# Four conditioned layers: ternary recurrence, softmax attention and MLPs, two batches

A Trainium2 kernel in raw Bass, and a series of changes to it. Each change is traced through the code, then its result is given.

Five instruction streams run four conditioned layers over two batches of 512 tokens, ordered by named semaphores. In each attention, q and k are split into bfloat16 pieces in `spl` and stacked by DMA into `QZ` and `KZ`; eight units of four heads then need row maxima before their scores. `schedule` interleaves the tensor engine's side work (maxima, `parts`, `out`, `proj`) through a ring of three PSUM banks, and the vector engine walks the same list in the same order. List `slots[j]` is issued before score iteration s = j, and unit u's first score, at s = 8u, waits for the DMA that writes its negated maxima into `QZ[MROW:MROW + 3]`. The number of maxima per unit, n, is 16 in the first attention and 11 in the causal one.

## The inputs

The reference program's inputs, by name, type and shape:

~~~text
x: float32 [2, 512, 128]
cond_1024: float32 [2, 128]
mask_BxS_bk0: bool [2, 512]
L0_cond_wi: float32 [128, 128]
L0_cond_ni: float32 [128]
L0_cond_wf: float32 [128, 128]
L0_cond_nf: float32 [128]
L0_cond_wg: float32 [128, 128]
L0_cond_ng: float32 [128]
L0_cond_wo: float32 [128, 128]
L0_cond_no_: float32 [128]
L0_cond_gn: float32 [128]
L0_cond_wm1: float32 [1024, 128]
L0_cond_nm1: float32 [128]
L0_cond_wm2: float32 [128, 512]
L0_cond_nm2: float32 [512]
L0_cond_wa0: float32 [128, 128]
L0_cond_na0: float32 [128]
L0_cond_wa1: float32 [1152, 128]
L0_cond_na1: float32 [128]
L0_cond_wa2: float32 [128, 576]
L0_cond_na2: float32 [576]
L0_cond_wa3: float32 [768, 128]
L0_cond_ba3: float32 [768]
L0_cond_na3: float32 [128]
L0_cond_wr: float32 [768]
L0_cond_wa4: float32 [768, 768]
L0_cond_ba4: float32 [768]
L0_cond_na4: float32 [768]
L1_cond_w_qkv: float32 [128, 384]
L1_cond_w_proj: float32 [128, 128]
L1_cond_b_proj: float32 [128]
L1_cond_w_fc1: float32 [128, 512]
L1_cond_b_fc1: float32 [512]
L1_cond_w_fc2: float32 [512, 128]
L1_cond_b_fc2: float32 [128]
L1_cond_w_ada: float32 [128, 768]
L1_cond_b_ada: float32 [768]
L2_cond_ada_w: float32 [128, 384]
L2_cond_ada_b: float32 [384]
L2_cond_ssm_w1: float32 [128, 128]
L2_cond_ssm_b1: float32 [128]
L2_cond_ssm_w2: float32 [128, 128]
L2_cond_ssm_b2: float32 [128]
L2_cond_bwd_w1: float32 [128, 128]
L2_cond_bwd_b1: float32 [128]
L2_cond_bwd_w2: float32 [128, 128]
L2_cond_bwd_b2: float32 [128]
L2_cond_ffada_w: float32 [128, 384]
L2_cond_ffada_b: float32 [384]
L2_cond_ff_w1: float32 [128, 256]
L2_cond_ff_b1: float32 [256]
L2_cond_ff_w2: float32 [256, 128]
L2_cond_ff_b2: float32 [128]
L3_cond_Wqkv: float32 [128, 384]
L3_cond_Wproj: float32 [128, 128]
L3_cond_bproj: float32 [128]
L3_cond_W1: float32 [128, 512]
L3_cond_b1: float32 [512]
L3_cond_W2: float32 [512, 128]
L3_cond_b2: float32 [128]
L3_cond_g1: float32 [128]
L3_cond_be1: float32 [128]
L3_cond_g2: float32 [128]
L3_cond_be2: float32 [128]
L3_cond_Wada: float32 [128, 768]
L3_cond_bada: float32 [768]
~~~

## The kernel

This version passes the check below. Parts that the changes do not touch are left out, as marked.

~~~python
import concourse.bass as bass
from concourse import mybir
from contextlib import ExitStack
F32, BF16, U8 = mybir.dt.float32, mybir.dt.bfloat16, mybir.dt.uint8
ACT = mybir.ActivationFunctionType
ALU = mybir.AluOpType
AX = mybir.AxisListType
B, S, D = 2, 512, 128
TB = S // 128
NH, HD = 16, D // 16
HG = 4
ADA = 576
ADC = 5
OUT6 = 6 * D
MAGIC = 12582912.0
SCALE = float(HD) ** -0.5
NEG = -1.0e30
PIECES = (0, 0, 0, 1, 1, 2)
PIECES_K = (0, 1, 2, 0, 1, 0)
KROWS = HD * len(PIECES)
MROW = 96
WA_N = (D, 2 * ADA, ADC * D, OUT6, 6 * OUT6)
WA_AT = (0, D, D + 2 * ADA, D + 2 * ADA + ADC * D, D + 2 * ADA + ADC * D + OUT6)
# ... lines 24 to 28 left out
ROWA = {"na0": 0, "na1": 128, "na2": 256, "na3": 832, "ba3": 960, "wr": 1728, "ba4": 2496, "na4": 3264}
ROWA_N = 4032
ATT_W = {"ada": 0, "qkv": 768, "proj": 1152, "fc1": 1280, "fc2": 1792}
ATT_WN = 2304
L2_W = {"ada": 0, "w1": 768, "w2": 1024, "f1": 1280, "f2": 1536}
L2_WN = 1792
COL = {"ada1": 0, "ada2": 4, "ada3": 8, "b1_1": 12, "b1_2a": 16, "b1_2f": 18, "b1_3": 20, "g1": 24, "be1": 25, "g2": 26, "be2": 27, "c": 28}
COL_N = 30
ROWG_N = 13 * D
def build(nc, x_in, out, wa_in, w0_in, w1_in, w2_in, w3_in, row0_in, rowa_in, rowg_in, col_in, mask_in, c_in, ident_in,
          cmask_in, inv_in, sel_in, fill_in):
    with ExitStack() as ctx:
        def sb(name, shape, dt=F32):
            return ctx.enter_context(nc.sbuf_tensor(name, shape, dt))
        sems = {}
        def sem(name):
            if name not in sems:
                sems[name] = ctx.enter_context(nc.semaphore(name))
            return sems[name]
# ... lines 48 to 51 left out
        QZ = big[:, 0:NH * B * S].rearrange("p (b h t) -> p h b t", h=NH, b=B)
        KZ = big[:, NH * B * S:].rearrange("p (b h t) -> p h b t", h=NH, b=B)
# ... lines 54 to 80 left out
        PS = [ctx.enter_context(nc.psum_tensor(f"ps{i}", [128, 512], F32)) for i in range(2)]
        E = [ctx.enter_context(nc.psum_tensor(f"pe{i}", [128, 2, 512], F32)) for i in range(2)]
        PS += [E[0][:, 0, :], E[0][:, 1, :], E[1][:, 0, :], E[1][:, 1, :]]
        PS += [ctx.enter_context(nc.psum_tensor(f"ps{i}", [128, 512], F32)) for i in range(6, 8)]
# ... lines 85 to 116 left out
        def gated_w(n, b, c):
            w, at = WG0[n] if b == 0 else (wg1, WG1_AT[n])
            return w[:, at + c * D:at + (c + 1) * D]
        def gate_bias(n, b):
            return gbc[:, n // 2, b, n % 2]
        spl = tern[:, 0:6 * B * S].rearrange("p (k i b t) -> p k i b t", k=2, i=3, b=B)
        resid = tern[:, 6 * B * S:6 * B * S + 4 * S].bitcast(F32).rearrange("p (k t) -> p k t", k=2)
        V = [scr[:, 4096 + 2048 * b:6144 + 2048 * b].rearrange("p (t h e) -> p t h e", t=TB, h=NH) for b in range(B)]
        P = scr[:, 0:2 * HG * S].rearrange("p (i h t) -> p i h t", i=2, h=HG)
# ... lines 126 to 128 left out
        nmr = sb("nmr", [128, 16])
        nmp = sb("nmp", [48, 2, 128], BF16)
        oT = scr[:, 8192:9216].rearrange("p (k t) -> p k t", k=2)
        rec = sb("rec", [128, 2, TB, HG])
        o_tok = xn[:, :, :].rearrange("p t (h e) -> p t h e", h=NH)
        onesrow = cmask[0:3, 0, :]
        block = ctx.enter_context(nc.Block())
        def chained(eng, name):
            count = [0]
            def link(ins):
                count[0] += 1
                ins.then_inc(sem(name), 1)
                eng.wait_ge(sem(name), count[0])
            return link
        def tiles(b):
            return range(TB * b, TB * b + TB)
        def bt(b):
            return slice(TB * b, TB * b + TB)
        def wide(ap, n=TB):
            return ap.rearrange("p (o k) -> p o k", o=1).broadcast_to([128, n, ap.shape[1]])
        def per_token(ap, k=D):
            return ap.rearrange("p (t o) -> p t o", o=1).broadcast_to([128, ap.shape[1], k])
        def bank3(i):
            return bank[i].rearrange("p (t d) -> p t d", d=D)
        PARTS = ([(4, wa_f, WA_AT[4] + i * 1152, 1152, WA_AT[4] + i * 1152) for i in range(4)]
                 + [(5 + j, w0_f, W0_AT[j], W0_N[j], NWA + W0_AT[j]) for j in range(6)])
        LAYERS = {1: (w1, ATT_W), 2: (w2, L2_W), 3: (w3, ATT_W)}
        NORMS = [(1, 0, 1e-5), (1, 2, 1e-5), (2, 0, 1e-6), (2, 2, 1e-6), (3, 0, 1e-5), (3, 2, 1e-5)]
        MLPS = {1: dict(w=w1, at=ATT_W["fc1"], n=4, bias=COL["b1_1"], func=ACT.Gelu),
                2: dict(w=w2, at=L2_W["w1"], n=2, bias=COL["b1_2a"], func=ACT.Gelu),
                3: dict(w=w2, at=L2_W["f1"], n=2, bias=COL["b1_2f"], func=ACT.Gelu_apprx_tanh),
                5: dict(w=w3, at=ATT_W["fc1"], n=4, bias=COL["b1_3"], func=ACT.Gelu)}
        SEQ = ((0, "att", 1), (1, "mlp", 1), (2, "mlp", 2), (3, "mlp", 3), (4, "att", 3), (5, "mlp", 5))
        def max_steps(causal):
            steps = []
            for qt in range(TB):
                w = 128 * (qt + 1) if causal else S
                hb = max(1, 512 // w) if causal else 1
                hb = 2 if hb == 3 else min(hb, HG)
                for h in range(0, HG, hb):
                    steps.append((qt, list(range(h, min(h + hb, HG))), w))
            return steps
        START = {10: "turn", 12: "qkv", 14: "split"}
        OUTSIDE = ("turn", "qkv", "split", "norm")
        LAG = 4
        EARLY = {38: "o_turn", 40: "proj", 42: "norm", 44: "n_turn"}
        MODULATED = 46
        TURNS = [(n, b) for n, _, _ in SEQ for b in range(B) if b or n not in (1, 5)]
        MLP_NO = {n: i for i, n in enumerate(MLPS)}
        TURN_BANK, QK_BANKS, V_BANKS = 4, (2, 3, 6, 2), (5, 3)
        RING = (0, 1, 7)
        def schedule(n):
            maxima = [("max", u, i) for u in range(8) for i in range(n)]
            at, slots = 0, [[]]
            def advance(to):
                nonlocal at
                while at < min(to, len(maxima)):
                    if at in START:
                        slots[-1].append((START[at], 1))
                    slots[-1].append(maxima[at])
                    at += 1
                    if at > n and at % n == LAG:
                        slots[-1].append(("parts", at // n - 1))
            ahead = n + 8
            advance(ahead)
            last = 8 * (len(maxima) - ahead) // n
            for s in range(64):
                slots.append([])
                advance(ahead + ((s + 1) * n + 7) // 8)
                if s == last + 1:
                    slots[-1].append(("parts", 7))
                if s >= 8 and s % 8 == 5:
                    slots[-1].append(("out", s // 8 - 1))
                if s in EARLY:
                    slots[-1].append((EARLY[s], 0))
            slots.append([("out", 7), ("o_turn", 1), ("proj", 1), ("norm", 1)])
            return slots
        def ring_place(n_max, item):
            ring_items = [x for slot in schedule(n_max) for x in slot if x[0] not in OUTSIDE]
            return ring_items.index(item)
        @block.sync
        def _(sp):
            def load(dst, src, name):
                sp.dma_start(dst, src).then_inc(sem(name), 16)
            load(crow[:], c_in, "ld_cond")
            load(rowa, rowa_in, "ld_cond")
# ... lines 215 to 224 left out
            load(w1[:], w1_in, "ld_w123")
            load(rowg[:], rowg_in.broadcast_to([128, ROWG_N]), "ld_w123")
            load(w2[:], w2_in, "ld_w123")
            load(w3[:], w3_in, "ld_w123")
            load(maskb[:], mask_in, "ld_w123")
            sp.wait_ge(sem("tern"), len(PARTS))
            sp.wait_ge(sem("params_rows"), 1)
            q_and_k = NH * B * S
            for at in (0, q_and_k):
                load(big[KROWS:MROW, at:at + q_and_k], fill_in[0:1, :].broadcast_to([MROW - KROWS, NH * B * S]), "filled")
            load(big[MROW:MROW + 3, q_and_k:], fill_in[1:2, :].broadcast_to([3, NH * B * S]), "filled")
            for a, (layer, causal) in enumerate(((1, False), (3, True))):
                def stack(b, i0, i1):
                    for i in range(i0, i1):
                        qk, j = i // len(PIECES), i % len(PIECES)
                        if j == 0:
                            sp.wait_ge(sem(f"a{a}_split"), 2 * b + qk + 1)
                        dst, piece = ((QZ, PIECES[j]), (KZ, PIECES_K[j]))[qk]
                        sp.dma_start(dst[HD * j:HD * j + HD, :, b, :],
                                     spl[:, qk, piece, b, :]).then_inc(sem(f"a{a}_stack{b}"), 16)
                n_dma = 2 * len(PIECES)
                stack(0, 0, n_dma)
                for u in range(2 * TB):
                    if 1 <= u <= 3:
                        stack(1, (u - 1) * n_dma // 3, u * n_dma // 3)
                    b, g = u // 4, u % 4
                    sp.wait_ge(sem(f"a{a}_nmp"), u + 1)
                    sp.dma_start(QZ[MROW:MROW + 3, HG * g:HG * g + HG, b, :], nmp[:, u % 2]).then_inc(sem(f"a{a}_mrow"), 16)
            for b in range(B):
                sp.wait_ge(sem("x_done"), b + 1)
                sp.dma_start(out[b].rearrange("(t p) d -> p t d", p=128), x_tok[:, bt(b)]).then_inc(sem("stored"), 16)
            sp.wait_ge(sem("stored"), 16 * B)
        @block.gpsimd
        def _(pool):
            link = chained(pool, "pool_chain")
            def inv_root(dst, src, wait, count, done, n):
                pool.wait_ge(sem(wait), count)
                nc.gpsimd.tensor_tensor(dst, src, half[0:src.shape[0], 0:n], ALU.pow).then_inc(sem(done), 1)
            link(nc.gpsimd.memset(half[:], -0.5))
            nc.gpsimd.memset(ones[:], 1.0).then_inc(sem("ones"), 1)
# ... lines 265 to 269 left out
            def root(stage, b):
                inv_root(rstd[:, bt(b)], var[:, bt(b)], stage, b + 1, stage + "_root", TB)
# ... lines 272 to 274 left out
            pool.wait_ge(sem("gates"), 3)
            for n, (w, at, k, layer, which) in enumerate((
                    (w1, ATT_W["proj"], 1, 0, 0), (w1, ATT_W["fc2"], 4, 0, 1), (w2, L2_W["w2"], 2, 1, 0),
                    (w2, L2_W["f2"], 2, 1, 1), (w3, ATT_W["proj"], 1, 2, 0), (w3, ATT_W["fc2"], 4, 2, 1))):
# ... lines 279 to 281 left out
                for b in (1, 0):
                    dst = wg1[:, WG1_AT[n]:WG1_AT[n] + k * D].rearrange("p (c d) -> p c d", c=k) if b else src
                    link(nc.gpsimd.tensor_tensor(dst, src, wide(gbc[:, layer, b, which], k), ALU.mult))
                    last = nc.gpsimd.tensor_tensor(gbc[:, layer, b, which], gbc[:, layer, b, which],
                                                   rowg[:, (6 + n) * D:(7 + n) * D], ALU.mult)
# ... lines 287 to 316 left out
            def n_root(n, b):
                inv_root(rstd[:, bt(b)], var[:, bt(b)], "n_var", B * n + b + 1, "n_root", TB)
# ... lines 319 to 350 left out
        def _(dve):
# ... lines 352 to 396 left out
            def norm_stats(b, eps, done):
                for t in tiles(b):
                    last = v.bn_stats(st6[:, t], x_tok[:, t])
                link(last)
                for t in tiles(b):
                    last = v.bn_aggr(mv[:, t], st6[:, t])
                link(last)
                v.tensor_scalar(var[:, bt(b)], mv[:, bt(b), 1], eps, None, ALU.add).then_inc(sem(done), 1)
            def normed(b, wait, count):
                dve.wait_ge(sem(wait), count)
                for t in tiles(b):
                    last = v.tensor_scalar(xn[:, t], x_tok[:, t], mv[:, t, 0:1], rstd[:, t:t + 1],
                                           ALU.subtract, ALU.mult)
                return last
            dve.wait_ge(sem("ld_cond"), 32)
            def row(name, n):
                return rowa[:, ROWA[name]:ROWA[name] + n]
            step = [0]
            def stats_rows(src, n, eps, fill, k):
                fill.pop(0)()
                dve.wait_ge(sem("c_ss"), k)
                v.tensor_scalar(cst[:, 1:2], cst[:, 0:1], 1.0 / n, eps, ALU.mult, ALU.add).then_inc(sem("c_ms"), 1)
                fill.pop(0)()
                dve.wait_ge(sem("c_root"), k)
# ... lines 421 to 443 left out
            def tern_wa(j, lo=0, n=None):
                return lambda: ternary(j, wa_f, WA_AT[j] + lo, n or WA_N[j], WA_AT[j] + lo)
            def nothing():
                pass
            def stats_x(b):
                def f():
                    if b == 0:
                        dve.wait_ge(sem("ld_x"), 16)
                    norm_stats(b, 1e-6, "ln_a")
                return f
            def normed_x(b):
                return lambda: link(normed(b, "ln_a_root", b + 1))
            def clip(i0, i1):
                def f():
                    for i in range(i0, i1):
                        _, w, at, n, _ = PARTS[i]
                        dve.wait_ge(sem("rounded"), i + 1)
                        v.tensor_scalar(w[:, at:at + n], w[:, at:at + n], MAGIC + 1.0, MAGIC - 1.0, ALU.min,
                                        ALU.max).then_inc(sem("clipped"), 1)
                return f
            def main_scales():
                dve.wait_ge(sem("ld_w0"), 16)
                weight_scales(2, 4, 11)
                dve.sem_inc(sem("wscales"), 1)
# ... lines 468 to 509 left out
            def mean_square(b, wait, src, n, eps, done):
                dve.wait_ge(sem(wait), b + 1)
                v.tensor_scalar(var[:, bt(b)], src, 1.0 / n, eps, ALU.mult, ALU.add).then_inc(sem(done), 1)
# ... lines 513 to 526 left out
            def amax(b, m, src):
                return v.tensor_reduce(q4[:, 0, m, bt(b)], src, AX.X, ALU.max, apply_absolute_value=True)
            def ints(b, m, wait, count, bk, done):
                dve.wait_ge(sem(wait), count)
                v.tensor_scalar(qT[:, m, b], bank[bk], MAGIC, None, ALU.subtract).then_inc(sem(done), 1)
# ... lines 532 to 540 left out
            def a_product(b, m):
                name = ("ni", "nf", "ng")[m]
                link(v.tensor_tensor(vq[m][:, bt(b)], mx[:, bt(b)], wide(row0[:, ROW0[name]:ROW0[name] + D]), ALU.mult))
                link(amax(b, m, vq[m][:, bt(b)]))
            def a_factors(b):
                dve.wait_ge(sem("ms_a_root"), b + 1)
                factors(b, slice(0, 3), slice(WI, WI + 3), rstd[:, bt(b)], "fac_a")
            def a_ints(b, m):
                ints(b, m, "qm_aT", 3 * b + m + 1, 4 * b + (0, 2, 0)[m], "qT_a")
            def a_dequantised(b):
                dve.wait_ge(sem("y_a"), b + 1)
                for m, bk in enumerate((1, 3, 2)):
                    last = v.tensor_tensor(vq[m][:, bt(b)], bank3(4 * b + bk), per_token(q4[:, 4, m, bt(b)]), ALU.mult)
                last.then_inc(sem("yd_a"), 1)
            def scan_input(b):
                dve.wait_ge(sem("sig_a"), b + 1)
                link(v.tensor_tensor(vq[0][:, bt(b)], vq[0][:, bt(b)], sg[0][:, bt(b)], ALU.mult))
                v.tensor_tensor(vq[0][:, bt(b)], vq[0][:, bt(b)], sg[1][:, bt(b)], ALU.mult).then_inc(sem("iv"), 1)
            def scan(b):
                dve.wait_ge(sem("fT"), b + 1)
                v.tensor_tensor_scan(oT[:, b], hT[:, b], bank[4 * b], 0.0, ALU.mult, ALU.add).then_inc(sem("scan"), 1)
            def gated_scan(b):
                dve.wait_ge(sem("o_tok"), b + 1)
                dve.wait_ge(sem("gg"), b + 1)
                v.tensor_tensor(vq[0][:, bt(b)], bank3(4 * b + 3), vq[2][:, bt(b)], ALU.mult).then_inc(sem("u_a"), 1)
            def o_product(b):
                dve.wait_ge(sem("u_a"), b + 1)
                link(v.tensor_tensor(vq[1][:, bt(b)], vq[0][:, bt(b)], wide(row0[:, ROW0["no"]:ROW0["no"] + D]), ALU.mult))
                amax(b, 0, vq[1][:, bt(b)])
# ... lines 570 to 577 left out
            def o_factors(b):
                s = bt(b)
                dve.wait_ge(sem("ms_u_root"), b + 1)
                link(v.tensor_tensor(rr[:, 1, s], rr[:, 1, s], rstd[:, s], ALU.mult))
                factors(b, 0, WO, rr[:, 1, s], "fac_o")
            def o_residual(b):
                link(gated_add(b, 0, "y_o", 4 * b + 1, 2 * D))
                norm_stats(b, 1e-6, "ln_b")
            def b_product(b):
                dve.wait_ge(sem("mx_b"), b + 1)
                link(v.tensor_tensor(xn[:, bt(b)], mx[:, bt(b)], wide(row0[:, ROW0["nm1"]:ROW0["nm1"] + D]), ALU.mult))
                link(amax(b, 0, xn[:, bt(b)]))
            def b_factors(b):
                dve.wait_ge(sem("ms_b_root"), b + 1)
                factors(b, 0, WM1, rstd[:, bt(b)], "fac_b")
            def hidden(t):
                dve.wait_ge(sem("h_sig"), t + 1)
                v.tensor_tensor(hu[:, t], bank[3 + 2 * (t % 2)], hv[:, t], ALU.mult).then_inc(sem("hu"), 1)
            def hidden_max(t):
                dve.wait_ge(sem("hv"), t + 1)
                ins = v.tensor_reduce(q4[:, 0, 1, t:t + 1], hv[:, t], AX.X, ALU.max, apply_absolute_value=True)
                if t % TB == TB - 1:
                    link(ins)
# ... lines 601 to 607 left out
            def h_factors(b):
                s = bt(b)
                dve.wait_ge(sem("ms_h_root"), b + 1)
                link(v.tensor_tensor(rr[:, 2, s], q4[:, 4, 0, s], rstd[:, s], ALU.mult))
                factors(b, 1, WM2, rr[:, 2, s], "fac_h")
            def h_ints(t):
                dve.wait_ge(sem("hqT_ps"), t + 1)
                if t >= 2:
                    dve.wait_ge(sem("h_out"), t - 1)
                v.tensor_scalar(hqT[:, t % 2], bank[t % 2], MAGIC, None, ALU.subtract).then_inc(sem("hqT"), 1)
            def norm(n, b):
                norm_stats(b, NORMS[n][2], "n_var")
                n_normed(n, b)
            def h_residual(b):
                dve.wait_ge(sem("h_out"), TB * (b + 1))
                link(gated_add(b, 1, None, 6 + b, 5 * D))
                norm_stats(b, NORMS[0][2], "n_var")
            def n_normed(n, b):
                normed(b, "n_root", B * n + b + 1).then_inc(sem("n_xn"), 1)
            def split_qk(a, b, qk):
                k = 2 * b + qk
                dve.wait_ge(sem(f"a{a}_hi"), k + 1)
                v.tensor_tensor(resid[:, qk], bank[QK_BANKS[k]], spl[:, qk, 0, b], ALU.subtract).then_inc(sem(f"a{a}_r"), 1)
                dve.wait_ge(sem(f"a{a}_mid"), k + 1)
                v.tensor_tensor(spl[:, qk, 2, b], resid[:, qk], spl[:, qk, 1, b], ALU.subtract).then_inc(sem(f"a{a}_split"), 1)
            def values(a, b):
                dve.wait_ge(sem(f"a{a}_v"), b + 1)
                if a == 0 and b == 0:
                    dve.wait_ge(sem("v_ready"), 2)
                v.tensor_copy(V[b][:, :, :, 0:8].rearrange("p t h e -> p (t h) e"),
                              bank[V_BANKS[b]].rearrange("p (t e) -> p t e", e=8)).then_inc(sem(f"a{a}_vs"), 1)
            for b in range(B):
                modulated(b, None, 0, "mx_a")
            for b in range(B):
                mean_square(b, "ss_a", ssq[:, 0, bt(b)], D, 1e-8, "ms_a")
            for m in range(3):
                a_product(0, m)
            a_factors(0)
# ... lines 646 to 696 left out
            hidden_max(TB + 2)
            h_ints(2)
            hidden_max(TB + 3)
            h_mean_square(1)
            h_ints(3)
            h_factors(1)
            h_residual(0)
            h_ints(TB)
            h_ints(TB + 1)
            n_normed(0, 0)
            h_ints(TB + 2)
            h_ints(TB + 3)
            split_qk(0, 0, 0)
            split_qk(0, 0, 1)
            h_residual(1)
            n_normed(0, 1)
            for n, kind, layer in SEQ:
                if kind == "att":
                    a, causal = (0, False) if layer == 1 else (1, True)
                    if a == 1:
                        for qk in range(2):
                            split_qk(a, 0, qk)
                    values(a, 0)
                    steps = max_steps(causal)
                    ring = 0
                    for item, u, *step_ in (x for slot in schedule(len(steps)) for x in slot):
                        if item in OUTSIDE:
                            if item == "norm":
                                n_normed(n + 1, u)
                            elif item == "split":
                                for qk in range(2):
                                    split_qk(a, u, qk)
                                values(a, u)
                            continue
                        src = bank[RING[ring % len(RING)]]
                        ring += 1
                        if item == "n_turn":
                            continue
                        dve.wait_ge(sem(f"a{a}_ring"), ring)
                        if item == "max":
                            qt, hs, w = steps[step_[0]]
                            if u >= 2 and step_[0] == 0:
                                dve.wait_ge(sem(f"a{a}_nm3"), u - 1)
                            dst = nm[:, u % 2].rearrange("p (h t) -> p h t", t=TB)[:, hs[0]:hs[-1] + 1, qt]
                            v.tensor_reduce(dst, src[:, 0:w * len(hs)].rearrange("p (h w) -> p h w", w=w),
                                            AX.X, ALU.max, negate=True).then_inc(sem(f"a{a}_max"), 1)
                        elif item == "parts":
                            if u >= 2:
                                dve.wait_ge(sem(f"a{a}_mrow"), 16 * (u - 1))
                            v.tensor_copy(nmp[:, u % 2], src.bitcast(BF16)[0:48, 0:128]).then_inc(sem(f"a{a}_nmp"), 1)
                        elif item == "o_turn":
                            v.tensor_copy(hT[:, u], src).then_inc(sem(f"a{a}_oTs"), 1)
                        elif item == "proj":
                            dve.wait_ge(sem("n_bias"), B * n + u + 1)
                            v.tensor_tensor(x_tok[:, bt(u)], x_tok[:, bt(u)], src.rearrange("p (t d) -> p t d", d=D),
                                            ALU.add).then_inc(sem(f"a{a}_x"), 1)
                            dve.wait_ge(sem(f"a{a}_x"), u + 1)
                            norm_stats(u, NORMS[n + 1][2], "n_var")
                        else:
                            b, g = u // 4, u % 4
                            src = src.rearrange("p (t h r) -> p t h r", t=TB, h=HG)
                            link(v.reciprocal(rec[:, u % 2], src[:, :, :, 8]))
                            v.tensor_tensor(o_tok[:, bt(b), HG * g:HG * g + HG, :], src[:, :, :, 0:8],
                                            rec[:, u % 2].rearrange("p t (h o) -> p t h o", o=1).broadcast_to([128, TB, HG, 8]),
                                            ALU.mult).then_inc(sem(f"a{a}_otok"), 1)
                else:
                    for b in range(B):
                        dve.wait_ge(sem("n_y"), B * MLP_NO[n] + b + 1)
                        dve.wait_ge(sem("n_bias"), B * n + b + 1)
                        if n == 2:
                            for i, t in enumerate(tiles(b)):
                                last = v.scalar_tensor_tensor(x_tok[:, t], bank[6 + b][:, i * D:(i + 1) * D],
                                                              maskf[:, t:t + 1], x_tok[:, t], ALU.mult, ALU.add)
# ... lines 770 to 774 left out
                        else:
                            norm(n + 1, b)
        @block.scalar
        def _(act):
# ... lines 779 to 784 left out
            def squares(count, n):
                act.wait_ge(sem("c_src"), count)
                s_.activation(junk[0:2, 0:n] if n <= 512 else jrow[:, 0:n], cs[:, 0:n], ACT.Square,
                              accum_out=cst[:, 0:1]).then_inc(sem("c_ss"), 1)
                act.wait_ge(sem("c_ss"), count)
            jrow = pbc[0:2, 0, :]
            def magnitudes(j, src, to, n):
                return s_.activation(tern[:, to:to + n], src[:, 0:n], ACT.Abs, accum_out=absum[:, j:j + 1])
            def rounded(i):
                j, w, at, n, _ = PARTS[i]
                src = w[:, at:at + n]
                s_.activation(src, src, ACT.Identity, bias=magic[:, 0:1], scale=wsc[:, j:j + 1]).then_inc(sem("rounded"), 1)
            def ternaries(i0, i1):
                for i in range(i0, i1):
                    _, w, at, n, to = PARTS[i]
                    act.wait_ge(sem("clipped"), i + 1)
                    s_.activation(tern[:, to:to + n], w[:, at:at + n], ACT.Identity,
                                  bias=magic[:, 1:2]).then_inc(sem("tern"), 1)
# ... lines 803 to 809 left out
            part = WA_N[4] // 2
            for i, j in enumerate((4, 11)):
                magnitudes(j, wa_f[:, WA_AT[4] + i * part:], WA_AT[4] + i * part, part)
            act.wait_ge(sem("c_gate"), 1)
# ... lines 814 to 835 left out
            def table(func):
                s_.activation(warm[:], ones[:, 0:1], func)
            def row_squares(b, wait, src, k, done):
                act.wait_ge(sem(wait), b + 1)
                for i, t in enumerate(tiles(b)):
                    last = s_.activation(junk[:, i * D:(i + 1) * D], src(b, i, t), ACT.Square, accum_out=ssq[:, k, t:t + 1])
                last.then_inc(sem(done), 1)
                act.wait_ge(sem(done), b + 1)
            def quantise(b, wait, count, src, m, dst, done):
                act.wait_ge(sem(wait), count)
                for t in tiles(b):
                    last = s_.activation(dst[:, t], src[:, t], ACT.Identity, bias=magic[:, 0:1], scale=q4[:, 3, m, t:t + 1])
                last.then_inc(sem(done), 1)
            for b in range(B):
# ... lines 850 to 876 left out
            def gate(t):
                act.wait_ge(sem("h_ps"), t + 1)
                s_.activation(hv[:, t], bank[2 + 2 * (t % 2)], ACT.Silu, scale=q4[:, 4, 0, t:t + 1]).then_inc(sem("h_sig"), 1)
            def hidden_squares(t):
                act.wait_ge(sem("hu"), t + 1)
                if t >= 1:
                    act.wait_ge(sem("ss_h"), t)
                s_.activation(junk[:, 0:512], hu[:, t], ACT.Square, accum_out=ssq[:, 3, t:t + 1]).then_inc(sem("ss_h"), 1)
            def quantised_hidden(t):
                act.wait_ge(sem("fac_h"), t // TB + 1)
                s_.activation(hv[:, t], hv[:, t], ACT.Identity, bias=magic[:, 0:1],
                              scale=q4[:, 3, 1, t:t + 1]).then_inc(sem("qm_h"), 1)
# ... lines 889 to 901 left out
                    act.wait_ge(sem("gates"), 3)
                s_.activation(hT[:, b], src, ACT.Identity, bias=modc[:, l - 1, k, b:b + 1],
                              scale=modc[:, l - 1, k + 1, b:b + 1]).then_inc(sem("n_hT"), 1)
            for n, kind, layer in SEQ:
                if kind == "att":
                    a, causal = (0, False) if layer == 1 else (1, True)
                    for b in range(B):
                        modulate(n, b, bank[TURN_BANK], "n_T", TURNS.index((n, b)) + 1)
                        for qk in range(2):
                            i = 2 * b + qk
                            act.wait_ge(sem(f"a{a}_qk"), i + 1)
                            s_.copy(spl[:, qk, 0, b], bank[QK_BANKS[i]]).then_inc(sem(f"a{a}_hi"), 1)
                            act.wait_ge(sem(f"a{a}_r"), i + 1)
                            s_.copy(spl[:, qk, 1, b], resid[:, qk]).then_inc(sem(f"a{a}_mid"), 1)
                    def unit_out(u):
                        act.wait_ge(sem(f"a{a}_pv"), TB * (u + 1))
                        if u >= 2:
                            act.wait_ge(sem(f"a{a}_otok"), u - 1)
                        s_.copy(oT[:, u % 2], bank[6]).then_inc(sem(f"a{a}_pvs"), 1)
                    e = 0
                    table(ACT.Exp)
                    for u in range(8):
                        for kt in range(TB):
                            q0 = 128 * kt if causal else 0
                            for p in range(2):
                                if kt == 1 and p == 1 and u >= 1:
                                    unit_out(u - 1)
                                if e == MODULATED:
                                    r = ring_place(len(max_steps(causal)), ("n_turn", 0))
                                    modulate(n + 1, 0, bank[RING[r % len(RING)]], f"a{a}_ring", r + 1)
                                e += 1
                                act.wait_ge(sem(f"a{a}_sc"), e)
# ... lines 934 to 952 left out
        def _(pe):
# ... lines 954 to 958 left out
            def rows_product(k, n, wj, outs):
                nch = (n + 127) // 128
                pe.wait_ge(sem("c_q"), k)
                for c in range(nch):
                    m = min(128, n - 128 * c)
                    last = t_.transpose(bank[0][0:m, 2 * c:2 * c + 2], cq[:, 128 * c:128 * c + m], ident[0:2, 0:2])
                last.then_inc(sem("c_qT"), 1)
                pe.wait_ge(sem("c_qTs"), k)
                width = WA_N[wj] // nch if wj != 2 else D
                for bk, lo, m in outs:
                    for c in range(nch):
                        r = min(128, n - 128 * c)
                        at = WA_AT[wj] + c * width + lo
                        last = t_.matmul(bank[bk][0:2, 0:m], cqT[0:r, 2 * c:2 * c + 2], tern[0:r, at:at + m],
# ... lines 973 to 981 left out
            pe.wait_ge(sem("cT"), 1)
            for l, w in enumerate((w1, w2, w3)):
                for k, part in enumerate((0, 1, 3, 4)):
                    t_.matmul(bank[6][:, 8 * l + 2 * k:8 * l + 2 * k + 2], w[:, part * D:(part + 1) * D], cT[:],
                              start=True, stop=True)
                for b in range(B):
                    for k, part in enumerate((2, 5)):
                        last = t_.matmul(bank[(1, 4, 5)[l]][:, (2 * b + k) * D:(2 * b + k + 1) * D], cbc[:, b],
                                         w[:, part * D:(part + 1) * D], start=True, stop=True)
# ... lines 991 to 996 left out
            for b in range(B):
                t_.matmul(bank[4 * b], sel[:, b], cs[:, 2 * D:OUT6], start=True, stop=True).then_inc(sem("pbc_rest"), 1)
            def turn(bk, src, b, done=None):
                for i, t in enumerate(tiles(b)):
                    last = t_.transpose(bank[bk][:, i * D:(i + 1) * D], src[:, t], ident[:])
                if done:
                    last.then_inc(sem(done), 1)
            def product(bk, m, b, j):
                at = NWA + W0_AT[j - 5]
                for i in range(TB):
                    last = t_.matmul(bank[bk][:, i * D:(i + 1) * D], qT[:, m, b, i * D:(i + 1) * D], tern[:, at:at + D],
                                     start=True, stop=True)
                return last
            pe.wait_ge(sem("tern"), len(PARTS))
            for b in range(B):
                pe.wait_ge(sem("pbc_copied"), b + 1)
# ... lines 1013 to 1071 left out
            def attention_turn(n, b):
                pe.wait_ge(sem("n_xn"), B * n + b + 1)
                turn(TURN_BANK, xn, b, "n_T")
            def attention_products(n, b):
# ... lines 1076 to 1079 left out
                for qk in range(2):
                    if b == 1 and qk == 1:
                        pe.wait_ge(sem(f"a{a}_split"), 1)
                    t_.matmul(bank[QK_BANKS[2 * b + qk]], w[:, at + qk * D:at + (qk + 1) * D], hT[:, b],
                              start=True, stop=True).then_inc(sem(f"a{a}_qk"), 1)
                if b == 1:
                    pe.wait_ge(sem(f"a{a}_split"), 2)
                for i in range(TB):
                    last = t_.matmul(bank[V_BANKS[b]][:, i * D:(i + 1) * D], hT[:, b, i * D:(i + 1) * D],
# ... lines 1089 to 1105 left out
            for n, kind, layer in SEQ:
                if kind == "att":
# ... lines 1108 to 1115 left out
                    def consumed(r):
                        if kinds[r] == "n_turn":
                            pe.wait_ge(sem("n_hT"), B * (n + 1) + 1)
                            return
                        name = {"max": "max", "parts": "nmp", "out": "otok", "o_turn": "oTs", "proj": "x"}[kinds[r]]
                        pe.wait_ge(sem(f"a{a}_{name}"), kinds[:r + 1].count(kinds[r]))
                    def ring_item(item, u, i=0):
                        if item in OUTSIDE:
                            if item == "turn":
                                attention_turn(n, u)
                            elif item == "qkv":
                                attention_products(n, u)
                            return
                        b, g = u // 4, u % 4
                        r = len(kinds)
                        kinds.append(item)
                        if r >= len(RING):
                            consumed(r - len(RING))
                        dst = bank[RING[r % len(RING)]]
                        if item == "parts":
                            pe.wait_ge(sem(f"a{a}_nm3"), u + 1)
                            last = t_.transpose(dst.bitcast(BF16)[0:48, 0:128], nm3[:, u % 2].rearrange("p i k -> p (i k)"),
                                                cmask[:, 0])
                        elif item == "out":
                            pe.wait_ge(sem(f"a{a}_pvs"), u + 1)
                            for k in range(TB):
                                last = t_.transpose(dst[:, k * D:(k + 1) * D], oT[:, u % 2, k * D:(k + 1) * D], ident[:])
                        elif item in ("o_turn", "n_turn"):
                            if item == "o_turn":
                                pe.wait_ge(sem(f"a{a}_otok"), 4 * (u + 1))
                            else:
                                pe.wait_ge(sem("n_xn"), B * (n + 1) + u + 1)
                            for k, t in enumerate(tiles(u)):
                                last = t_.transpose(dst[:, k * D:(k + 1) * D], xn[:, t], ident[:])
                        elif item == "proj":
                            pe.wait_ge(sem(f"a{a}_oTs"), u + 1)
                            pe.wait_ge(sem("wg"), 6)
                            for k in range(TB):
                                last = t_.matmul(dst[:, k * D:(k + 1) * D], hT[:, u, k * D:(k + 1) * D],
                                                 gated_w(n, u, 0), start=True, stop=True)
                        else:
                            qt, hs, wd = steps[i]
                            if u == 4 and i == 0:
                                pe.wait_ge(sem(f"a{a}_split"), 4)
                                pe.wait_ge(sem(f"a{a}_stack1"), 16 * 2 * len(PIECES))
                            for k, h in enumerate(hs):
                                o = dst[:, k * wd:(k + 1) * wd]
                                last = t_.matmul(o, QZ[0:MROW, HG * g + h, b, qt * 128:(qt + 1) * 128],
                                                 KZ[0:MROW, HG * g + h, b, 0:wd], start=True, stop=not causal)
                                if causal:
                                    last = t_.matmul(o[:, wd - 128:wd], cmask[:, 0], cmask[:, 1], start=False, stop=True)
                        last.then_inc(sem(f"a{a}_ring"), 1)
                    def probs_out(u, kt):
# ... lines 1169 to 1171 left out
                        if kt == 0 and u >= 1:
                            pe.wait_ge(sem(f"a{a}_pvs"), u)
                        for h in range(HG):
                            last = t_.matmul(bank[6][32 * h:32 * h + 32, q0:S], V[b][:, kt, HG * g + h, :],
                                             P[:, kt % 2, h, q0:S], start=(kt == 0), stop=(kt == TB - 1),
                                             tile_position=(0, 32 * h))
                        last.then_inc(sem(f"a{a}_pv"), 1)
                    pe.wait_ge(sem(f"a{a}_stack0"), 16 * 2 * len(PIECES))
                    pe.wait_ge(sem("filled"), 16 * 3)
                    pe.wait_ge(sem("n_var"), B * n + 2)
                    for x in slots[0]:
                        ring_item(*x)
                    pe.wait_ge(sem(f"a{a}_split"), 4)
                    pe.wait_ge(sem(f"a{a}_vs"), 2)
                    for s in range(64):
                        u, kt, p = s // 8, s // 2 % 4, s % 2
                        b, g = u // 4, u % 4
                        q0 = 128 * kt if causal else 0
                        if kt == 0 and p == 0:
                            pe.wait_ge(sem(f"a{a}_mrow"), 16 * (u + 1))
                        if s >= 2:
                            pe.wait_ge(sem(f"a{a}_p"), s - 1)
                        for j in range(2):
                            h = HG * g + 2 * p + j
                            o = E[s % 2][:, j, q0:S]
                            last = t_.matmul(o, KZ[0:MROW + 3, h, b, kt * 128:(kt + 1) * 128],
                                             QZ[0:MROW + 3, h, b, q0:S], start=True, stop=not causal)
                            if causal:
                                last = t_.matmul(o[:, 0:128], cmask[:, 0], cmask[:, 2], start=False, stop=True)
                        last.then_inc(sem(f"a{a}_sc"), 1)
                        for x in slots[s + 1]:
                            ring_item(*x)
# ... lines 1204 to 1210 left out
                else:
                    m = MLPS[n]
                    for b in range(B):
                        if (n, b) in TURNS and b == 0:
                            pe.wait_ge(sem("n_xn"), B * n + 1)
                            turn(0, xn, 0, "n_T")
                        if (n, b) in TURNS:
                            pe.wait_ge(sem("n_hT"), B * n + b + 1)
                            for c in range(m["n"]):
                                mlp_in(n, b, c)
                        if b == 0:
                            pe.wait_ge(sem("n_xn"), B * n + 2)
                            turn(1, xn, 1, "n_T")
                        pe.wait_ge(sem(f"n{n}_hid"), m["n"] * (b + 1))
                        for i in range(TB):
# ... lines 1226 to 1229 left out
def kernel(**inputs):
# ... lines 1231 to 1235 left out
    def z(name):
        return g["L0_cond_" + name]
    def chunks(w, n):
        return w.reshape(n, 128, -1).transpose(1, 0, 2).reshape(128, -1)
# ... lines 1240 to 1243 left out
    def by_feature(w):
        qk = w[:, :2 * D].reshape(D, 2, NH, HD).transpose(0, 1, 3, 2).reshape(D, 2 * D)
        return np.concatenate([qk, w[:, 2 * D:]], 1)
    w1 = np.concatenate([g["L1_cond_w_ada"], by_feature(g["L1_cond_w_qkv"]), g["L1_cond_w_proj"], g["L1_cond_w_fc1"],
                         chunks(g["L1_cond_w_fc2"], 4)], 1)
# ... lines 1249 to 1269 left out
    arrays = {
# ... lines 1271 to 1274 left out
        "inv": np.tile(np.array([1.0 / k for k in numel], np.float32), (128, 1)), "sel": sel,
# ... lines 1276 to 1279 left out
    ap = {k: nc.dram_tensor("in_" + k, v.shape, mybir.dt.from_np(v.dtype), kind="ExternalInput").ap()
          for k, v in arrays.items()}
    out = nc.dram_tensor("out_x", (B, S, D), F32, kind="ExternalOutput").ap()
# ... lines 1283 to 1287 left out
~~~

## The check

Each version is built for the chip and then run in the instruction-level simulator with its race detector on. The run must end, and the outputs must be finite and agree with the reference within bounds. A version can fail by a data race (a PSUM bank conflict among them), a semaphore race, a deadlock, NaN or inf, wrong values, a read of memory that it has not written, or a refusal by the build. The simulator fills memory that was never written with NaN and refuses most reads of bytes that still belong to an earlier tile.

## Change 1, to the kernel above

~~~diff
--- before.py
+++ after.py
@@ -168,9 +168,9 @@
                 for h in range(0, HG, hb):
                     steps.append((qt, list(range(h, min(h + hb, HG))), w))
             return steps
-        START = {10: "turn", 12: "qkv", 14: "split"}
-        OUTSIDE = ("turn", "qkv", "split", "norm")
-        LAG = 4
+        START = {3: "turn", 6: "qkv", 9: "q_high", 10: "k_high", 11: "low"}
+        OUTSIDE = ("turn", "qkv", "q_high", "k_high", "low", "norm")
+        LAG = 2
         EARLY = {38: "o_turn", 40: "proj", 42: "norm", 44: "n_turn"}
         MODULATED = 46
         TURNS = [(n, b) for n, _, _ in SEQ for b in range(B) if b or n not in (1, 5)]
@@ -189,12 +189,13 @@
                     at += 1
                     if at > n and at % n == LAG:
                         slots[-1].append(("parts", at // n - 1))
-            ahead = n + 8
-            advance(ahead)
+            ahead = n + n // 2
+            first = n + 4
+            advance(min(first, ahead))
             last = 8 * (len(maxima) - ahead) // n
             for s in range(64):
                 slots.append([])
-                advance(ahead + ((s + 1) * n + 7) // 8)
+                advance(min(ahead + ((s + 1) * n + 7) // 8, first + (s + 1) * n // 5))
                 if s == last + 1:
                     slots[-1].append(("parts", 7))
                 if s >= 8 and s % 8 == 5:
@@ -249,7 +250,7 @@
                         stack(1, (u - 1) * n_dma // 3, u * n_dma // 3)
                     b, g = u // 4, u % 4
                     sp.wait_ge(sem(f"a{a}_nmp"), u + 1)
-                    sp.dma_start(QZ[MROW:MROW + 3, HG * g:HG * g + HG, b, :], nmp[:, u % 2]).then_inc(sem(f"a{a}_mrow"), 16)
+                    sp.dma_start(QZ[MROW:MROW + 3, HG * g:HG * g + HG, b, :], nmp[:, u % 2]).then_inc(sem(f"a{a}_mrow{u % 2}"), 16)
             for b in range(B):
                 sp.wait_ge(sem("x_done"), b + 1)
                 sp.dma_start(out[b].rearrange("(t p) d -> p t d", p=128), x_tok[:, bt(b)]).then_inc(sem("stored"), 16)
@@ -624,12 +625,18 @@
                 norm_stats(b, NORMS[0][2], "n_var")
             def n_normed(n, b):
                 normed(b, "n_root", B * n + b + 1).then_inc(sem("n_xn"), 1)
-            def split_qk(a, b, qk):
+            def less_high(a, b, qk):
                 k = 2 * b + qk
                 dve.wait_ge(sem(f"a{a}_hi"), k + 1)
                 v.tensor_tensor(resid[:, qk], bank[QK_BANKS[k]], spl[:, qk, 0, b], ALU.subtract).then_inc(sem(f"a{a}_r"), 1)
-                dve.wait_ge(sem(f"a{a}_mid"), k + 1)
+            def low(a, b, qk):
+                dve.wait_ge(sem(f"a{a}_mid"), 2 * b + qk + 1)
                 v.tensor_tensor(spl[:, qk, 2, b], resid[:, qk], spl[:, qk, 1, b], ALU.subtract).then_inc(sem(f"a{a}_split"), 1)
+            def split_qk(a, b):
+                less_high(a, b, 0)
+                less_high(a, b, 1)
+                low(a, b, 0)
+                low(a, b, 1)
             def values(a, b):
                 dve.wait_ge(sem(f"a{a}_v"), b + 1)
                 if a == 0 and b == 0:
@@ -706,16 +713,14 @@
             n_normed(0, 0)
             h_ints(TB + 2)
             h_ints(TB + 3)
-            split_qk(0, 0, 0)
-            split_qk(0, 0, 1)
+            split_qk(0, 0)
             h_residual(1)
             n_normed(0, 1)
             for n, kind, layer in SEQ:
                 if kind == "att":
                     a, causal = (0, False) if layer == 1 else (1, True)
                     if a == 1:
-                        for qk in range(2):
-                            split_qk(a, 0, qk)
+                        split_qk(a, 0)
                     values(a, 0)
                     steps = max_steps(causal)
                     ring = 0
@@ -742,7 +747,7 @@
                                             AX.X, ALU.max, negate=True).then_inc(sem(f"a{a}_max"), 1)
                         elif item == "parts":
                             if u >= 2:
-                                dve.wait_ge(sem(f"a{a}_mrow"), 16 * (u - 1))
+                                dve.wait_ge(sem(f"a{a}_mrow{u % 2}"), 16 * (u // 2))
                             v.tensor_copy(nmp[:, u % 2], src.bitcast(BF16)[0:48, 0:128]).then_inc(sem(f"a{a}_nmp"), 1)
                         elif item == "o_turn":
                             v.tensor_copy(hT[:, u], src).then_inc(sem(f"a{a}_oTs"), 1)
@@ -911,6 +916,8 @@
                             i = 2 * b + qk
                             act.wait_ge(sem(f"a{a}_qk"), i + 1)
                             s_.copy(spl[:, qk, 0, b], bank[QK_BANKS[i]]).then_inc(sem(f"a{a}_hi"), 1)
+                        for qk in range(2):
+                            i = 2 * b + qk
                             act.wait_ge(sem(f"a{a}_r"), i + 1)
                             s_.copy(spl[:, qk, 1, b], resid[:, qk]).then_inc(sem(f"a{a}_mid"), 1)
                     def unit_out(u):
@@ -1188,7 +1195,7 @@
                         b, g = u // 4, u % 4
                         q0 = 128 * kt if causal else 0
                         if kt == 0 and p == 0:
-                            pe.wait_ge(sem(f"a{a}_mrow"), 16 * (u + 1))
+                            pe.wait_ge(sem(f"a{a}_mrow{u % 2}"), 16 * (u // 2 + 1))
                         if s >= 2:
                             pe.wait_ge(sem(f"a{a}_p"), s - 1)
                         for j in range(2):
~~~

The change splits `split_qk` into `less_high` and `low`, renames the scheduled split items, paces the maxima differently with `LAG` 2, and gives `a{a}_mrow` one semaphore per parity. Two things are to be checked: whether each `a{a}_mrow{u % 2}` wait counts exactly the DMAs it needs, and whether the vector engine's loop over `schedule` performs batch 1's split and `values` under the item names now in `START`.

Units 0, 2, 4, 6 raise one semaphore by 16 each, and units 1, 3, 5, 7 the other. Before unit u, u // 2 units share its parity, so `16 * (u // 2)` stands for unit u - 2, the last reader of `nmp[:, u % 2]`, and `16 * (u // 2 + 1)` adds unit u's own DMA. The counts are exact.

`START` emits `"q_high"`, `"k_high"` and `"low"`, all in `OUTSIDE`. The vector engine's loop still tests only `"norm"` and `"split"`, so the three items run straight to `continue`. Batch 1 gets no `less_high`, `low` or `values`: `a0_r` and `a0_split` stay at 2, `a0_vs` at 1. The old branch also passes three arguments to the two-argument `split_qk`, but no item reaches that call.

With n = 16, `slots[0]` holds 20 maxima and one `parts`, 21 ring items. The tensor engine issues them and waits for `a0_split` at 4. The vector engine consumes 21 and waits for `a0_ring` at 22, an item of `slots[1]` behind that wait. The scalar engine waits for `a0_r` at 3 and the sync engine for `a0_split` at 3. Nothing can move.

Verdict: it deadlocks.

Result: the version deadlocked.

~~~text
DeadlockException: Deadlock detected!
simulate(): machine quiescent with 29 timeline(s) still parked — deadlock:
  core 0 I-1212: parked on SemWait { wait: SyncWait { sync_type: semaphore, id: 212, ant_name: Some("a0_ring"), wait_mode: sem_ge_imm, wait_value: Some(22), wait_reg: None }, receive_overhead_ns: 7 }
  core 0 I-1214: parked on DeviceAcquire { device: Engine { engine: DVE, component: WAIT_STAGE }, role: OTHER, parts: DeviceParts { mask: 65535, mode: 0 } }
  core 0 I-1216: parked on DeviceAcquire { device: Engine { engine: DVE, component: WAIT_STAGE }, role: OTHER, parts: DeviceParts { mask: 65535, mode: 0 } }
  core 0 I-1218: parked on DeviceAcquire { device: Engine { engine: DVE, component: WAIT_STAGE }, role: OTHER, parts: DeviceParts { mask: 65535, mode: 0 } }
[cut]
~~~

## Change 2, to the kernel above

This one passes the check and is taken as given; a later change starts from it.

~~~diff
--- before.py
+++ after.py
@@ -189,7 +189,7 @@
                     at += 1
                     if at > n and at % n == LAG:
                         slots[-1].append(("parts", at // n - 1))
-            ahead = n + 8
+            ahead = n + 11
             advance(ahead)
             last = 8 * (len(maxima) - ahead) // n
             for s in range(64):
@@ -249,7 +249,7 @@
                         stack(1, (u - 1) * n_dma // 3, u * n_dma // 3)
                     b, g = u // 4, u % 4
                     sp.wait_ge(sem(f"a{a}_nmp"), u + 1)
-                    sp.dma_start(QZ[MROW:MROW + 3, HG * g:HG * g + HG, b, :], nmp[:, u % 2]).then_inc(sem(f"a{a}_mrow"), 16)
+                    sp.dma_start(QZ[MROW:MROW + 3, HG * g:HG * g + HG, b, :], nmp[:, u % 2]).then_inc(sem(f"a{a}_mrow{u % 2}"), 16)
             for b in range(B):
                 sp.wait_ge(sem("x_done"), b + 1)
                 sp.dma_start(out[b].rearrange("(t p) d -> p t d", p=128), x_tok[:, bt(b)]).then_inc(sem("stored"), 16)
@@ -742,7 +742,7 @@
                                             AX.X, ALU.max, negate=True).then_inc(sem(f"a{a}_max"), 1)
                         elif item == "parts":
                             if u >= 2:
-                                dve.wait_ge(sem(f"a{a}_mrow"), 16 * (u - 1))
+                                dve.wait_ge(sem(f"a{a}_mrow{u % 2}"), 16 * (u // 2))
                             v.tensor_copy(nmp[:, u % 2], src.bitcast(BF16)[0:48, 0:128]).then_inc(sem(f"a{a}_nmp"), 1)
                         elif item == "o_turn":
                             v.tensor_copy(hT[:, u], src).then_inc(sem(f"a{a}_oTs"), 1)
@@ -1188,7 +1188,7 @@
                         b, g = u // 4, u % 4
                         q0 = 128 * kt if causal else 0
                         if kt == 0 and p == 0:
-                            pe.wait_ge(sem(f"a{a}_mrow"), 16 * (u + 1))
+                            pe.wait_ge(sem(f"a{a}_mrow{u % 2}"), 16 * (u // 2 + 1))
                         if s >= 2:
                             pe.wait_ge(sem(f"a{a}_p"), s - 1)
                         for j in range(2):
~~~

## Change 3, on top of change 2

~~~diff
--- before.py
+++ after.py
@@ -168,9 +168,9 @@
                 for h in range(0, HG, hb):
                     steps.append((qt, list(range(h, min(h + hb, HG))), w))
             return steps
-        START = {10: "turn", 12: "qkv", 14: "split"}
-        OUTSIDE = ("turn", "qkv", "split", "norm")
-        LAG = 4
+        START = {3: "turn", 6: "qkv", 9: "q_high", 10: "k_high", 11: "low"}
+        OUTSIDE = ("turn", "qkv", "q_high", "k_high", "low", "norm")
+        LAG = 2
         EARLY = {38: "o_turn", 40: "proj", 42: "norm", 44: "n_turn"}
         MODULATED = 46
         TURNS = [(n, b) for n, _, _ in SEQ for b in range(B) if b or n not in (1, 5)]
@@ -189,12 +189,13 @@
                     at += 1
                     if at > n and at % n == LAG:
                         slots[-1].append(("parts", at // n - 1))
-            ahead = n + 11
-            advance(ahead)
+            ahead = n + n // 2
+            first = n + 4
+            advance(min(first, ahead))
             last = 8 * (len(maxima) - ahead) // n
             for s in range(64):
                 slots.append([])
-                advance(ahead + ((s + 1) * n + 7) // 8)
+                advance(min(ahead + ((s + 1) * n + 7) // 8, first + (s + 1) * n // 5))
                 if s == last + 1:
                     slots[-1].append(("parts", 7))
                 if s >= 8 and s % 8 == 5:
@@ -624,12 +625,18 @@
                 norm_stats(b, NORMS[0][2], "n_var")
             def n_normed(n, b):
                 normed(b, "n_root", B * n + b + 1).then_inc(sem("n_xn"), 1)
-            def split_qk(a, b, qk):
+            def less_high(a, b, qk):
                 k = 2 * b + qk
                 dve.wait_ge(sem(f"a{a}_hi"), k + 1)
                 v.tensor_tensor(resid[:, qk], bank[QK_BANKS[k]], spl[:, qk, 0, b], ALU.subtract).then_inc(sem(f"a{a}_r"), 1)
-                dve.wait_ge(sem(f"a{a}_mid"), k + 1)
+            def low(a, b, qk):
+                dve.wait_ge(sem(f"a{a}_mid"), 2 * b + qk + 1)
                 v.tensor_tensor(spl[:, qk, 2, b], resid[:, qk], spl[:, qk, 1, b], ALU.subtract).then_inc(sem(f"a{a}_split"), 1)
+            def split_qk(a, b):
+                less_high(a, b, 0)
+                less_high(a, b, 1)
+                low(a, b, 0)
+                low(a, b, 1)
             def values(a, b):
                 dve.wait_ge(sem(f"a{a}_v"), b + 1)
                 if a == 0 and b == 0:
@@ -706,16 +713,14 @@
             n_normed(0, 0)
             h_ints(TB + 2)
             h_ints(TB + 3)
-            split_qk(0, 0, 0)
-            split_qk(0, 0, 1)
+            split_qk(0, 0)
             h_residual(1)
             n_normed(0, 1)
             for n, kind, layer in SEQ:
                 if kind == "att":
                     a, causal = (0, False) if layer == 1 else (1, True)
                     if a == 1:
-                        for qk in range(2):
-                            split_qk(a, 0, qk)
+                        split_qk(a, 0)
                     values(a, 0)
                     steps = max_steps(causal)
                     ring = 0
@@ -723,9 +728,13 @@
                         if item in OUTSIDE:
                             if item == "norm":
                                 n_normed(n + 1, u)
-                            elif item == "split":
-                                for qk in range(2):
-                                    split_qk(a, u, qk)
+                            elif item == "q_high":
+                                less_high(a, u, 0)
+                            elif item == "k_high":
+                                low(a, u, 0)
+                                less_high(a, u, 1)
+                            elif item == "low":
+                                low(a, u, 1)
                                 values(a, u)
                             continue
                         src = bank[RING[ring % len(RING)]]
@@ -911,6 +920,8 @@
                             i = 2 * b + qk
                             act.wait_ge(sem(f"a{a}_qk"), i + 1)
                             s_.copy(spl[:, qk, 0, b], bank[QK_BANKS[i]]).then_inc(sem(f"a{a}_hi"), 1)
+                        for qk in range(2):
+                            i = 2 * b + qk
                             act.wait_ge(sem(f"a{a}_r"), i + 1)
                             s_.copy(spl[:, qk, 1, b], resid[:, qk]).then_inc(sem(f"a{a}_mid"), 1)
                     def unit_out(u):
~~~

The change divides each split into `less_high` and `low`, schedules batch 1's pieces as `q_high`, `k_high` and `low`, reorders the scalar engine's copies, and repaces the maxima with `LAG` 2. Two things are to be checked: whether the waits on `a{a}_hi`, `a{a}_r` and `a{a}_mid` form no cycle in the new order, and whether `resid` and banks 2 and 3 are overwritten only after their last reads.

For each batch the scalar engine now makes both `a{a}_hi` copies, which need only `a{a}_qk`, and then both `a{a}_mid` copies, which need `a{a}_r`. For batch 0 the vector engine runs `less_high` twice, then `low` twice. For batch 1, `q_high` needs `a{a}_hi` 3 and raises `a{a}_r` to 3; `k_high` needs `a{a}_mid` 3, then `a{a}_hi` 4, and raises `a{a}_r` to 4; `low` needs `a{a}_mid` 4. The tensor engine's batch 1 k product waits for `a{a}_split` 1, a batch 0 count. Every wait points backwards, so there is no cycle. All `START` indices are below 15, the smaller first advance.

`resid[:, qk]` is rewritten by batch 1 only after batch 0's `low`, which waited for the scalar engine's read through `a{a}_mid`. Bank 2 is rewritten after `a{a}_split` 1 and bank 3 after 2; each `low` follows its `less_high` through `a{a}_r` and `a{a}_mid`. Scores reuse both banks after `a{a}_split` 4 and `a{a}_vs` 2.

`parts` u falls in `slots[8u - 3]` for n = 16 and `slots[8u - 2]` for n = 11, units 1 to 6; unit 7's falls in `slots[54]`, before s = 56.

Verdict: it passes the check.

Result: the version passed the check.

## Change 4, to the kernel above

~~~diff
--- before.py
+++ after.py
@@ -170,7 +170,7 @@
             return steps
         START = {10: "turn", 12: "qkv", 14: "split"}
         OUTSIDE = ("turn", "qkv", "split", "norm")
-        LAG = 4
+        LAG = 8
         EARLY = {38: "o_turn", 40: "proj", 42: "norm", 44: "n_turn"}
         MODULATED = 46
         TURNS = [(n, b) for n, _, _ in SEQ for b in range(B) if b or n not in (1, 5)]
@@ -189,7 +189,7 @@
                     at += 1
                     if at > n and at % n == LAG:
                         slots[-1].append(("parts", at // n - 1))
-            ahead = n + 8
+            ahead = n + 11
             advance(ahead)
             last = 8 * (len(maxima) - ahead) // n
             for s in range(64):
~~~

The change raises `LAG` from 4 to 8 and `ahead` from `n + 8` to `n + 11`, so `parts` follows more of the next unit's maxima. Two things are to be checked: whether every unit's `parts` is issued before the tensor engine waits on `a{a}_mrow` for that unit, and whether unit 4's first maximum can obtain `a{a}_stack1`, whose DMAs follow earlier `a{a}_nmp` waits.

`parts` u now follows (u + 1)n + 8 maxima. Unit 0 needs 24 of the 27 in `slots[0]` for n = 16, and 19 of the 22 for n = 11. Units 1 to 6 fall in `slots[8u - 1]` and `slots[8u - 2]`. `last` is 50 and 48, so unit 7 falls in `slots[52]` and `slots[50]`. Every slot is at or before 8u, so `parts` precedes the wait at s = 8u. Each is also behind the previous unit's wait at s = 8(u - 1); for unit 7 that wait is at s = 48, ahead of `slots[50]`. A DMA that lifts `a{a}_mrow` past 16u is therefore issued only after the wait for 16u has passed.

Batch 1's twelve stacking DMAs go out in fours, at u = 1, 2 and 3 of the sync loop. The last four follow the wait for `a{a}_nmp` at 3, which `parts` 2 raises after 3n + 8 maxima: 56 or 41. Unit 4's first maximum has index 64 or 44, so it stands behind `parts` 2 in the ring order. `parts` 2 waits for unit 0's DMA and lies behind the score loop's wait for unit 1's; both are queued ahead of those four, so `a{a}_stack1` reaches 192.

Verdict: it passes the check.

Result: the version passed the check.
